# A change to a kernel

A Trainium2 kernel in raw Bass for eight cores. Each change is traced through the code before it is run; then its result is given, and at the end why.

## The inputs

From the reference program:

~~~python
kernel_name = 'mk_seq_postln_d1_jaxref_2048_cf7bdc'
def setup_inputs(seed: int = 0):
    np.random.seed(seed)
    _w = jnp.asarray
    def _L0_attn_setup():
        import jax, jax.numpy as jnp
        import numpy as np
        B, S, D = (2, 2048, 2048)
        H, HD = (16, 128)
        SCALE = 1.0 / np.sqrt(HD)
        key = jax.random.key(seed)
        ks = jax.random.split(key, 5)
        return {'Q_input': jax.random.normal(ks[0], (B, S, D), dtype=jnp.float32), 'Wq': jax.random.normal(ks[1], (D, H * HD), dtype=jnp.float32) * D ** (-0.5), 'Wk': jax.random.normal(ks[2], (D, HD), dtype=jnp.float32) * D ** (-0.5), 'Wv': jax.random.normal(ks[3], (D, HD), dtype=jnp.float32) * D ** (-0.5), 'Wo': jax.random.normal(ks[4], (H * HD, D), dtype=jnp.float32) * (H * HD) ** (-0.5)}
    _L0_attn_in = _L0_attn_setup()
    def _L0_ffn_setup():
        import jax, jax.numpy as jnp
        import numpy as np
        DIM_IN = 2048
        DIM_HIDDEN = 8192
        key = jax.random.key(seed)
        k_x, k_g, k_u, k_d = jax.random.split(key, 4)
        s_in = 1.0 / np.sqrt(DIM_IN)
        s_hid = 1.0 / np.sqrt(DIM_HIDDEN)
        x = jax.random.normal(k_x, (4, 2048, DIM_IN), dtype=jnp.float32)
        w_gate = jax.random.uniform(k_g, (DIM_HIDDEN, DIM_IN), jnp.float32, -s_in, s_in)
        w_up = jax.random.uniform(k_u, (DIM_HIDDEN, DIM_IN), jnp.float32, -s_in, s_in)
        w_down = jax.random.uniform(k_d, (DIM_IN, DIM_HIDDEN), jnp.float32, -s_hid, s_hid)
        return {'x': x, 'w_gate': w_gate, 'w_up': w_up, 'w_down': w_down}
    _L0_ffn_in = _L0_ffn_setup()
    _d = {
        "L0_attn_Q_input": _L0_attn_in["Q_input"],
        "L0_attn_Wq": _L0_attn_in["Wq"],
        "L0_attn_Wk": _L0_attn_in["Wk"],
        "L0_attn_Wv": _L0_attn_in["Wv"],
        "L0_attn_Wo": _L0_attn_in["Wo"],
        "L0_ffn_w_gate": _L0_ffn_in["w_gate"],
        "L0_ffn_w_up": _L0_ffn_in["w_up"],
        "L0_ffn_w_down": _L0_ffn_in["w_down"],
    }
    _x0 = _d["L0_attn_Q_input"]
    _d["L0_attn_Q_input"] = jax.random.normal(jax.random.fold_in(jax.random.key(seed), 1), (4, 4096, 2048), dtype=_x0.dtype)
    del _x0
    return _d
~~~

## The kernel

This version passes the check below.

~~~python
import numpy as np
import ml_dtypes
import concourse.bass as bass
import concourse.mybir as mybir
from contextlib import ExitStack
F32 = mybir.dt.float32
BF16 = mybir.dt.bfloat16
I32 = mybir.dt.int32
AF = mybir.ActivationFunctionType
ALU = mybir.AluOpType
AP = bass.AP
D = 2048
T = 2048
KT = 16
H = 16
NB = 4
NPAIR = 1024
PSLOT = 18
VW = 130
TR_AT = 5
Q3_AT = 7
RING = 4
NUNIT = 96
SCALE = float(1.0 / np.sqrt(128.0))
EPS = 1e-5
MAGIC = 1597463007.0
CHUNKS = [0, 4, 1, 5, 2, 6, 3, 7]
SEM_NAMES = [
    "d_id", "d_wkv", "d_wo",
    "d_wq0", "d_wq1", "d_wq2", "d_wq3", "d_wq4", "d_wq5", "d_wq6", "d_wq7",
    "d_xt00", "d_xt01", "d_xt10", "d_xt11", "d_xt20", "d_xt21",
    "d_x0", "d_x1", "d_y1f0", "d_y1f1", "d_y1b",
    "d_y1T0", "d_y1T1", "d_y1T2", "d_y1T3",
    "d_w0", "d_w1", "d_w2", "d_w3",
    "d_r20", "d_r21", "d_r22", "d_r23", "d_r24", "d_r25", "d_r26", "d_r27",
    "d_out0", "d_out1", "d_out2", "d_out3", "d_out4", "d_out5", "d_out6", "d_out7",
    "s_init", "s_k", "s_kf", "s_v", "s_vn", "s_q", "s_qf",
    "s_st", "s_exp", "s_pv", "s_rcp", "s_hn", "s_tr", "s_hoe",
    "s_wo", "s_r1v", "s_bn", "s_ag", "s_nw", "s_y1", "s_y1b",
    "s_gate", "s_up", "s_silu", "s_gated", "s_du", "s_down", "s_r2v",
    "s_bn2", "s_ag2", "s_rst2", "s_y2",
]
def wo_slot(gp):
    gg, o = divmod(gp - 267, 16)
    if gg < 0 or o == 15:
        return gg, ()
    return gg, (0, 1) if o == 0 else (o + 1,)
def last_pairs(gp):
    idx, p = divmod(gp, 16)
    if idx == 0 or p < 2:
        return (gp - 2,) if gp >= 2 else ()
    if p < Q3_AT:
        return ()
    k = 2 * (p - Q3_AT)
    if k > p - 2:
        return (gp - 2,)
    return tuple(idx * 16 + c for c in (k, k + 1) if c <= p - 2)
def build():
    nc = bass.Bass("TRN2", target_bir_lowering=False)
    xt_h = nc.dram_tensor("xt_h", [8 * 128, KT * 512], F32, kind="ExternalInput")
    xn_h = nc.dram_tensor("xn_h", [T, D], F32, kind="ExternalInput")
    wkv_h = nc.dram_tensor("wkv_h", [128, KT * 256], F32, kind="ExternalInput")
    wq_h = nc.dram_tensor("wq_h", [8 * 128, 2 * KT * 128], F32, kind="ExternalInput")
    wo_h = nc.dram_tensor("wo_h", [4 * 128, 4 * D], F32, kind="ExternalInput")
    wf_h = nc.dram_tensor("wf_h", [NUNIT * 128, 4096], F32, kind="ExternalInput")
    id_h = nc.dram_tensor("id_h", [128, 128], BF16, kind="ExternalInput")
    y1f_hbm = nc.dram_tensor("y1f_hbm", [T, D], F32, kind="Internal")
    y1b_hbm = nc.dram_tensor("y1b_hbm", [T, D], BF16, kind="Internal")
    y_h = nc.dram_tensor("y_h", [T, D], F32, kind="ExternalOutput")
    with ExitStack() as ctx:
        E = ctx.enter_context
        QHY = E(nc.sbuf_tensor("QHY", [128, 32768], BF16))
        WB = E(nc.sbuf_tensor("WB", [128, 32768], BF16))
        KV = E(nc.sbuf_tensor("KV", [128, 4096 + 32 * VW], BF16))
        PX = E(nc.sbuf_tensor("PX", [128, 28672], BF16))
        SR = E(nc.sbuf_tensor("SR", [128, 512], F32))
        RC = E(nc.sbuf_tensor("RC", [128, 512], F32))
        IDN = E(nc.sbuf_tensor("IDN", [128, 128], BF16))
        RCP = E(nc.sbuf_tensor("RCP", [128, 8], F32))
        BN1 = E(nc.sbuf_tensor("BN1", [128, 24], F32))
        MV1 = E(nc.sbuf_tensor("MV1", [128, 2], F32))
        BN2 = E(nc.sbuf_tensor("BN2", [128, 192], F32))
        MV2 = E(nc.sbuf_tensor("MV2", [128, 16], F32))
        RS1 = E(nc.sbuf_tensor("RS1", [128, 1], F32))
        RS2 = E(nc.sbuf_tensor("RS2", [128, 8], F32))
        NM2 = E(nc.sbuf_tensor("NM2", [128, 8], F32))
        NVE = E(nc.sbuf_tensor("NVE", [128, 8], F32))
        NTI = E(nc.sbuf_tensor("NTI", [128, 8], I32))
        NTT = E(nc.sbuf_tensor("NTT", [128, 8], F32))
        stA = E(nc.psum_tensor("stA", [128, 1024], F32))
        stB = E(nc.psum_tensor("stB", [128, 1024], F32))
        ho0 = E(nc.psum_tensor("ho0", [128, 512], F32))
        ho1 = E(nc.psum_tensor("ho1", [128, 512], F32))
        hoC = E(nc.psum_tensor("hoC", [128, 512], F32))
        wop = E(nc.psum_tensor("wop", [128, 512], F32))
        S = {n: E(nc.semaphore(n)) for n in SEM_NAMES}
        PXf = PX[:, :].bitcast(F32)
        WBf = WB[:, :].bitcast(F32)
        st2 = (stA, stB)
        ho2 = (ho0, ho1)
        bank = (stA[:, 0:512], stA[:, 512:1024], stB[:, 0:512], stB[:, 512:1024],
                ho0[:, :], ho1[:, :], hoC[:, :], wop[:, :])
        hn = (SR[:, :].bitcast(BF16)[:, 0:512], RC[:, :].bitcast(BF16)[:, 0:512])
        hoCb = hoC[:, :].bitcast(BF16)
        silub = (SR[:, :], RC[:, :])
        def xc(slot, i):
            return PX[:, slot * 8192 + i * 512: slot * 8192 + (i + 1) * 512]
        def wkv(i, v):
            return PX[:, 24576 + i * 256 + v * 128: 24576 + i * 256 + (v + 1) * 128]
        def wq(f, i):
            return WB[:, f * 2048 + i * 128: f * 2048 + (i + 1) * 128]
        def wo(f, a, b):
            return WB[:, f * 2048 + a: f * 2048 + b]
        def qhy(f, a, b):
            return QHY[:, f * 2048 + a: f * 2048 + b]
        def kt_ap(t):
            return KV[:, t * 128:(t + 1) * 128]
        def vn_ap(t):
            return KV[:, 4096 + t * VW: 4096 + t * VW + 129]
        def pt_ap(gp, sub, qt):
            a = (gp % PSLOT) * 1024 + sub * 512 + qt * 128
            return PX[:, a:a + 128]
        def r1(row, a, b):
            o = 9216 + (row % 2) * 2048
            return PXf[:, o + a:o + b]
        Y1B = PX[:, 26624:28672]
        def unit(n, a, b):
            o = (n % RING) * 4096
            return PX[:, o + a:o + b]
        def gated(j, a, b):
            if j < 8:
                return KV[:, j * 1024 + a: j * 1024 + b]
            return PX[:, 18432 + (j - 8) * 1024 + a: 18432 + (j - 8) * 1024 + b]
        def r2(tt, a, b):
            return WBf[:, tt * 2048 + a: tt * 2048 + b]
        block = E(nc.Block())
        @block.gpsimd
        def _(e):
            e.dma_start(PX[:, 24576:28672], wkv_h[:, :]).then_inc(S["d_wkv"], 16)
            for ci, c in enumerate(CHUNKS):
                slot = ci % 3
                if ci >= 3:
                    if CHUNKS[ci - 3] < 4:
                        e.wait_ge(S["s_q"], 16 * (CHUNKS[ci - 3] + 1))
                    else:
                        e.wait_ge(S["s_v"], ci - 2)
                for hf in range(2):
                    e.dma_start(PX[:, slot * 8192 + hf * 4096: slot * 8192 + (hf + 1) * 4096],
                                xt_h[c * 128:(c + 1) * 128, hf * 4096:(hf + 1) * 4096]
                                ).then_inc(S["d_xt%d%d" % (slot, hf)], 16)
                if ci == 0:
                    for j in range(8):
                        e.dma_start(WB[:, j * 4096:(j + 1) * 4096],
                                    wq_h[j * 128:(j + 1) * 128, :]).then_inc(S["d_wq%d" % j], 16)
            e.wait_ge(S["s_q"], 64)
            for j in range(4):
                e.dma_start(WB[:, j * 8192:(j + 1) * 8192],
                            wo_h[j * 128:(j + 1) * 128, :]).then_inc(S["d_wo"], 16)
            for n in range(2 * NUNIT):
                if n == 0:
                    e.wait_ge(S["s_pv"], NPAIR)
                if n >= RING:
                    qq, r = divmod(n - RING, 24)
                    if r < 16:
                        e.wait_ge(S["s_up"], (qq * 16 + r + 1) * 2)
                    elif r % 2 == 0:
                        e.wait_ge(S["s_du"], qq * 4 + (r - 16) // 2 + 1)
                    else:
                        e.wait_ge(S["s_down"], (qq * 4 + (r - 16) // 2 + 1) * 8)
                u = n % NUNIT
                e.dma_start(unit(n, 0, 4096), wf_h[u * 128:(u + 1) * 128, :]
                            ).then_inc(S["d_w%d" % (n % RING)], 16)
        @block.sync
        def _(e):
            e.dma_start(IDN[:, :], id_h[:, :]).then_inc(S["d_id"], 16)
            e.wait_ge(S["s_v"], 8)
            for row in range(2):
                e.dma_start(r1(row, 0, 2048), xn_h[row * 128:(row + 1) * 128, :]
                            ).then_inc(S["d_x%d" % row], 16)
            for row in range(16):
                e.wait_ge(S["s_y1"], row + 1)
                e.dma_start(y1f_hbm[row * 128:(row + 1) * 128, :], r1(row, 0, 2048)
                            ).then_inc(S["d_y1f%d" % (row % 2)], 16)
                e.wait_ge(S["s_y1b"], row + 1)
                e.dma_start(y1b_hbm[row * 128:(row + 1) * 128, :], Y1B
                            ).then_inc(S["d_y1b"], 16)
                e.wait_ge(S["d_y1f%d" % (row % 2)], 16 * (row // 2 + 1))
                if row + 2 < 16:
                    e.dma_start(r1(row, 0, 2048), xn_h[(row + 2) * 128:(row + 3) * 128, :]
                                ).then_inc(S["d_x%d" % (row % 2)], 16)
                if row % 4 == 3:
                    b = row // 4
                    e.wait_ge(S["d_y1b"], 16 * (row + 1))
                    for i in range(KT):
                        e.dma_start(qhy(i, b * 512, (b + 1) * 512),
                                    y1b_hbm[b * 512:(b + 1) * 512, i * 128:(i + 1) * 128],
                                    transpose=True).then_inc(S["d_y1T%d" % b], 16)
            e.wait_ge(S["s_wo"], 48 + 16)
            for tt in range(8):
                e.dma_start(r2(tt, 0, 2048), y1f_hbm[tt * 128:(tt + 1) * 128, :]
                            ).then_inc(S["d_r2%d" % tt], 16)
            for tt in range(8):
                e.wait_ge(S["s_y2"], tt + 1)
                e.dma_start(y_h[tt * 128:(tt + 1) * 128, :], r2(tt, 0, 2048)
                            ).then_inc(S["d_out%d" % tt], 16)
            for tt in range(8):
                e.wait_ge(S["d_out%d" % tt], 16)
                e.dma_start(r2(tt, 0, 2048), y1f_hbm[(8 + tt) * 128:(9 + tt) * 128, :]
                            ).then_inc(S["d_r2%d" % tt], 16)
            for tt in range(8):
                e.wait_ge(S["s_y2"], 8 + tt + 1)
                e.dma_start(y_h[(8 + tt) * 128:(9 + tt) * 128, :], r2(tt, 0, 2048)
                            ).then_inc(S["d_out%d" % tt], 16)
            for tt in range(8):
                e.wait_ge(S["d_out%d" % tt], 32)
        @block.tensor
        def _(e):
            e.wait_ge(S["d_wkv"], 16)
            e.wait_ge(S["d_id"], 16)
            for ci, c in enumerate(CHUNKS):
                slot = ci % 3
                if ci >= 1:
                    e.wait_ge(S["s_kf"], ci)
                for i in range(KT):
                    if i % 8 == 0:
                        e.wait_ge(S["d_xt%d%d" % (slot, i // 8)], 16 * (ci // 3 + 1))
                    mm = e.matmul(ho0[:, :], wkv(i, 0), xc(slot, i),
                                  start=(i == 0), stop=(i == KT - 1))
                mm.then_inc(S["s_k"], 1)
                if ci >= 1:
                    e.wait_ge(S["s_vn"], ci)
                for i in range(KT):
                    for j in range(4):
                        mm = e.matmul(ho1[:, j * 128:(j + 1) * 128],
                                      xc(slot, i)[:, j * 128:(j + 1) * 128], wkv(i, 1),
                                      start=(i == 0 and j == 0), stop=(i == KT - 1),
                                      skip_group_check=True)
                mm.then_inc(S["s_v"], 1)
                if c < 4:
                    for f in range(16):
                        gq = c * 16 + f
                        if c == 0 and f % 2 == 0:
                            e.wait_ge(S["d_wq%d" % (f // 2)], 16)
                        if gq >= 4:
                            e.wait_ge(S["s_qf"], gq - 3)
                        for i in range(KT):
                            mm = e.matmul(bank[gq % 4], wq(f, i), xc(slot, i),
                                          start=(i == 0), stop=(i == KT - 1))
                        mm.then_inc(S["s_q"], 1)
            e.wait_ge(S["s_kf"], 8)
            e.wait_ge(S["s_vn"], 8)
            e.wait_ge(S["s_qf"], 64)
            e.wait_ge(S["s_init"], 1)
            def pv_main(gp):
                idx, p = divmod(gp, 16)
                if p == 0 and idx >= 2:
                    e.wait_ge(S["s_hn"], 2 * (idx - 1))
                for sub in range(2):
                    t = 2 * p + sub
                    for qt in range(3):
                        e.matmul(ho2[idx % 2][:, qt * 129:(qt + 1) * 129],
                                 pt_ap(gp, sub, qt), vn_ap(t),
                                 start=(t == 0 and qt == 0), stop=(t == 31),
                                 skip_group_check=True)
            def pv_last(gp):
                idx, p = divmod(gp, 16)
                if p == 0 and idx >= 1:
                    e.wait_ge(S["s_hoe"], idx)
                for sub in range(2):
                    t = 2 * p + sub
                    mm = e.matmul(hoC[:, 0:129], pt_ap(gp, sub, 3), vn_ap(t),
                                  start=(t == 0), stop=(t == 31))
                mm.then_inc(S["s_pv"], 1)
            def transposes(idx):
                e.wait_ge(S["s_hn"], 2 * (idx + 1))
                for j in range(4):
                    tr = e.transpose(hoCb[:, j * 128:(j + 1) * 128],
                                     hn[idx % 2][:, j * 128:(j + 1) * 128], IDN[:, :])
                tr.then_inc(S["s_tr"], 1)
            def wo_mm(gg, f):
                row, dc = divmod(gg, 4)
                if f == 0:
                    if gg == 0:
                        e.wait_ge(S["d_wo"], 64)
                    if gg % 16 == 0:
                        e.wait_ge(S["s_hoe"], gg + 16)
                    if gg >= 1:
                        e.wait_ge(S["s_r1v"], gg)
                mm = e.matmul(wop[:, :], qhy(f, row * 128, (row + 1) * 128),
                              wo(f, dc * 512, (dc + 1) * 512),
                              start=(f == 0), stop=(f == 15))
                if f == 15:
                    mm.then_inc(S["s_wo"], 1)
            for gp in range(NPAIR):
                idx, p = divmod(gp, 16)
                b, h = divmod(idx, 16)
                if gp >= 2:
                    e.wait_ge(S["s_exp"], gp - 1)
                for sub in range(2):
                    t = 2 * p + sub
                    mm = e.matmul(st2[p % 2][:, sub * 512:(sub + 1) * 512], kt_ap(t),
                                  qhy(h, b * 512, (b + 1) * 512), start=True, stop=True)
                mm.then_inc(S["s_st"], 1)
                if gp >= 2:
                    pv_main(gp - 2)
                for g3 in last_pairs(gp):
                    pv_last(g3)
                if p == TR_AT and idx >= 1:
                    transposes(idx - 1)
                gg, fs = wo_slot(gp)
                for f in fs:
                    wo_mm(gg, f)
            for gp in (NPAIR - 2, NPAIR - 1):
                e.wait_ge(S["s_exp"], gp + 1)
                pv_main(gp)
                for g3 in last_pairs(gp + 2):
                    pv_last(g3)
            for f in range(6, 16):
                wo_mm(47, f)
            e.wait_ge(S["s_hoe"], 63)
            for qt in range(4):
                for f in range(16):
                    if qt == 0 and f == 3:
                        transposes(63)
                    if qt == 0 and f == 15:
                        e.wait_ge(S["s_hoe"], 64)
                    for dc in range(4):
                        bk = (qt % 2) * 4 + dc
                        if f == 0 and qt == 1 and bk == 7:
                            e.wait_ge(S["s_r1v"], 48)
                        if f == 0 and qt >= 2:
                            e.wait_ge(S["s_r1v"], 48 + (qt - 2) * 4 + dc + 1)
                        mm = e.matmul(bank[bk],
                                      qhy(f, 1536 + qt * 128, 1536 + (qt + 1) * 128),
                                      wo(f, dc * 512, (dc + 1) * 512),
                                      start=(f == 0), stop=(f == 15))
                        if f == 15:
                            mm.then_inc(S["s_wo"], 1)
            for blk in range(2):
                e.wait_ge(S["d_y1T%d" % (2 * blk)], 256)
                e.wait_ge(S["d_y1T%d" % (2 * blk + 1)], 256)
                for q in range(4):
                    qq = blk * 4 + q
                    for j in range(16):
                        n = qq * 24 + j
                        e.wait_ge(S["d_w%d" % (n % RING)], 16 * (n // RING + 1))
                        for tc in range(2):
                            pi = (qq * 16 + j) * 2 + tc
                            pr = pi % 4
                            if j < 2:
                                if qq == 0:
                                    e.wait_ge(S["s_r1v"], 48 + (12 if pr < 2 else 16))
                                else:
                                    e.wait_ge(S["s_r2v"], (qq - 1) * 32 + 24 + 2 * pr + 2)
                            else:
                                e.wait_ge(S["s_gated"], pi - 3)
                            ta = blk * 1024 + tc * 512
                            for i in range(KT):
                                mm = e.matmul(bank[2 * pr], unit(n, i * 128, (i + 1) * 128),
                                              qhy(i, ta, ta + 512),
                                              start=(i == 0), stop=(i == KT - 1))
                            mm.then_inc(S["s_gate"], 1)
                            for i in range(KT):
                                mm = e.matmul(bank[2 * pr + 1],
                                              unit(n, 2048 + i * 128, 2048 + (i + 1) * 128),
                                              qhy(i, ta, ta + 512),
                                              start=(i == 0), stop=(i == KT - 1))
                            mm.then_inc(S["s_up"], 1)
                    for dc in range(4):
                        for u in range(2):
                            n = qq * 24 + 16 + dc * 2 + u
                            e.wait_ge(S["d_w%d" % (n % RING)], 16 * (n // RING + 1))
                            if dc == 0:
                                e.wait_ge(S["s_gated"], qq * 32 + 16 * (u + 1))
                            for tt in range(8):
                                if u == 0:
                                    if dc == 0:
                                        e.wait_ge(S["s_gated"], qq * 32 + 28 + tt // 2 + 1)
                                    else:
                                        e.wait_ge(S["s_r2v"], (qq * 4 + dc - 1) * 8 + tt + 1)
                                for hh in range(8):
                                    mm = e.matmul(bank[tt],
                                                  gated(u * 8 + hh, tt * 128, (tt + 1) * 128),
                                                  unit(n, hh * 512, (hh + 1) * 512),
                                                  start=(u == 0 and hh == 0),
                                                  stop=(u == 1 and hh == 7))
                                if u == 1:
                                    mm.then_inc(S["s_down"], 1)
                                elif tt == 7:
                                    mm.then_inc(S["s_du"], 1)
        @block.scalar
        def _(e):
            for gp in range(NPAIR):
                idx, p = divmod(gp, 16)
                e.wait_ge(S["s_st"], gp + 1)
                if gp >= PSLOT:
                    e.wait_ge(S["s_pv"], gp - PSLOT + 1)
                e.activation(PX[:, (gp % PSLOT) * 1024:(gp % PSLOT + 1) * 1024], st2[p % 2][:, :],
                             AF.Exp, scale=SCALE).then_inc(S["s_exp"], 1)
            e.wait_ge(S["s_hoe"], 64)
            for blk in range(2):
                for pl in range(128):
                    pi = blk * 128 + pl
                    e.wait_ge(S["s_gate"], pi + 1)
                    if pi >= 2:
                        e.wait_ge(S["s_gated"], pi - 1)
                    e.activation(silub[pi % 2], bank[2 * (pi % 4)], AF.Silu
                                 ).then_inc(S["s_silu"], 1)
                for tt in range(8):
                    if tt % 4 == 0:
                        e.wait_ge(S["s_rst2"], blk * 2 + tt // 4 + 1)
                    e.activation(r2(tt, 0, 2048), r2(tt, 0, 2048), AF.Identity,
                                 scale=RS2[:, tt:tt + 1], bias=NM2[:, tt:tt + 1]
                                 ).then_inc(S["s_y2"], 1)
        @block.vector
        def _(e):
            e.memset(AP(KV, 4096 + 128, [[4096 + 32 * VW, 128], [VW, 32]]), 1.0
                     ).then_inc(S["s_init"], 1)
            nw = [0]
            def newton(var, y, n):
                ve, ti, t = NVE[:, 0:n], NTI[:, 0:n], NTT[:, 0:n]
                e.tensor_scalar(ve, var, EPS, None, ALU.add).then_inc(S["s_nw"], 1)
                nw[0] += 1
                e.wait_ge(S["s_nw"], nw[0])
                e.tensor_scalar(ti, ve.bitcast(I32), 1, None, ALU.logical_shift_right
                                ).then_inc(S["s_nw"], 1)
                nw[0] += 1
                e.wait_ge(S["s_nw"], nw[0])
                e.tensor_scalar(y.bitcast(I32), ti, -1.0, MAGIC, ALU.mult, ALU.add
                                ).then_inc(S["s_nw"], 1)
                nw[0] += 1
                for _ in range(4):
                    e.wait_ge(S["s_nw"], nw[0])
                    e.tensor_tensor(t, y, y, ALU.mult).then_inc(S["s_nw"], 1)
                    nw[0] += 1
                    e.wait_ge(S["s_nw"], nw[0])
                    e.scalar_tensor_tensor(t, t, -0.5, ve, ALU.mult, ALU.mult
                                           ).then_inc(S["s_nw"], 1)
                    nw[0] += 1
                    e.wait_ge(S["s_nw"], nw[0])
                    e.scalar_tensor_tensor(y, t, 1.5, y, ALU.add, ALU.mult
                                           ).then_inc(S["s_nw"], 1)
                    nw[0] += 1
                e.wait_ge(S["s_nw"], nw[0])
            for ci, c in enumerate(CHUNKS):
                e.wait_ge(S["s_k"], ci + 1)
                e.tensor_copy(KV[:, c * 512:(c + 1) * 512], ho0[:, :]).then_inc(S["s_kf"], 1)
                e.wait_ge(S["s_v"], ci + 1)
                e.tensor_copy(AP(KV, 4096 + 4 * c * VW, [[4096 + 32 * VW, 128], [VW, 4], [1, 128]]),
                              AP(ho1, 0, [[512, 128], [128, 4], [1, 128]])
                              ).then_inc(S["s_vn"], 1)
                if c < 4:
                    for f in range(16):
                        gq = c * 16 + f
                        e.wait_ge(S["s_q"], gq + 1)
                        e.tensor_copy(qhy(f, c * 512, (c + 1) * 512), bank[gq % 4]
                                      ).then_inc(S["s_qf"], 1)
            def ln_row(row):
                e.wait_ge(S["s_bn"], 4 * (row + 1))
                if row >= 1:
                    e.wait_ge(S["s_y1"], row)
                e.bn_aggr(MV1[:, :], BN1[:, :]).then_inc(S["s_ag"], 1)
                e.wait_ge(S["s_ag"], row + 1)
                newton(MV1[:, 1:2], RS1[:, :], 1)
                e.tensor_scalar(r1(row, 0, 2048), r1(row, 0, 2048), MV1[:, 0:1], RS1[:, :],
                                ALU.subtract, ALU.mult).then_inc(S["s_y1"], 1)
                if row >= 1:
                    e.wait_ge(S["d_y1b"], 16 * row)
                e.wait_ge(S["s_y1"], row + 1)
                e.tensor_copy(Y1B, r1(row, 0, 2048)).then_inc(S["s_y1b"], 1)
            def wo_evac(gg):
                row, dc = divmod(gg, 4)
                e.wait_ge(S["s_wo"], gg + 1)
                if dc == 0:
                    e.wait_ge(S["d_x%d" % (row % 2)], 16 * (row // 2 + 1))
                a = r1(row, dc * 512, (dc + 1) * 512)
                e.tensor_tensor(a, wop[:, :], a, ALU.add).then_inc(S["s_r1v"], 1)
                e.wait_ge(S["s_r1v"], gg + 1)
                e.bn_stats(BN1[:, dc * 6:(dc + 1) * 6], a).then_inc(S["s_bn"], 1)
                if dc == 3:
                    ln_row(row)
            def ho_norm(idx):
                r0 = 4 * (idx % 2)
                ho = ho2[idx % 2]
                e.wait_ge(S["s_pv"], 16 * (idx + 1))
                e.reciprocal(RCP[:, r0 + 3:r0 + 4], hoC[:, 128:129]).then_inc(S["s_rcp"], 1)
                e.reciprocal(RCP[:, r0:r0 + 3], AP(ho, 128, [[512, 128], [129, 3]])
                             ).then_inc(S["s_rcp"], 1)
                if idx >= 2:
                    e.wait_ge(S["s_tr"], idx - 1)
                e.wait_ge(S["s_rcp"], 2 * idx + 1)
                e.tensor_scalar(hn[idx % 2][:, 384:512], hoC[:, 0:128],
                                RCP[:, r0 + 3:r0 + 4], None, ALU.mult).then_inc(S["s_hn"], 1)
                e.wait_ge(S["s_rcp"], 2 * idx + 2)
                e.tensor_tensor(hn[idx % 2][:, 0:384].rearrange("p (a b) -> p a b", a=3),
                                AP(ho, 0, [[512, 128], [129, 3], [1, 128]]),
                                AP(RCP, r0, [[8, 128], [1, 3], [0, 128]]),
                                ALU.mult).then_inc(S["s_hn"], 1)
            def ho_back(idx):
                b, h = divmod(idx, 16)
                e.wait_ge(S["s_tr"], idx + 1)
                e.tensor_copy(qhy(h, b * 512, (b + 1) * 512), hoCb[:, 0:512]
                              ).then_inc(S["s_hoe"], 1)
            for gp in range(NPAIR):
                idx, p = divmod(gp, 16)
                b, h = divmod(idx, 16)
                if p == 2 and idx >= 1:
                    ho_norm(idx - 1)
                if p == TR_AT and idx >= 1:
                    ho_back(idx - 1)
                gg, fs = wo_slot(gp)
                if fs and fs[-1] == 15:
                    wo_evac(gg)
            ho_norm(63)
            wo_evac(47)
            ho_back(63)
            for qt in range(4):
                row = 12 + qt
                for dc in range(4):
                    g = qt * 4 + dc
                    e.wait_ge(S["s_wo"], 48 + g + 1)
                    if dc == 0:
                        e.wait_ge(S["d_x%d" % (row % 2)], 16 * (row // 2 + 1))
                    a = r1(row, dc * 512, (dc + 1) * 512)
                    e.tensor_tensor(a, bank[(qt % 2) * 4 + dc], a, ALU.add
                                    ).then_inc(S["s_r1v"], 1)
                    e.wait_ge(S["s_r1v"], 48 + g + 1)
                    e.bn_stats(BN1[:, dc * 6:(dc + 1) * 6], a).then_inc(S["s_bn"], 1)
                ln_row(row)
            for blk in range(2):
                for q in range(4):
                    qq = blk * 4 + q
                    if qq >= 1:
                        e.wait_ge(S["s_down"], qq * 32)
                    for j in range(16):
                        for tc in range(2):
                            pi = (qq * 16 + j) * 2 + tc
                            e.wait_ge(S["s_silu"], pi + 1)
                            e.wait_ge(S["s_up"], pi + 1)
                            if pi == 16:
                                e.wait_ge(S["d_y1f0"], 16 * 8)
                                e.wait_ge(S["d_y1f1"], 16 * 8)
                                e.wait_ge(S["s_y1b"], 16)
                            e.tensor_tensor(gated(j, tc * 512, (tc + 1) * 512), silub[pi % 2],
                                            bank[2 * (pi % 4) + 1], ALU.mult
                                            ).then_inc(S["s_gated"], 1)
                    for dc in range(4):
                        for tt in range(8):
                            dn = (qq * 4 + dc) * 8 + tt
                            e.wait_ge(S["s_down"], dn + 1)
                            if q == 0 and dc == 0:
                                e.wait_ge(S["d_r2%d" % tt], 16 * (blk + 1))
                            a = r2(tt, dc * 512, (dc + 1) * 512)
                            e.tensor_tensor(a, bank[tt], a, ALU.add).then_inc(S["s_r2v"], 1)
                            if q == 3:
                                e.wait_ge(S["s_r2v"], dn + 1)
                                o = (tt * 4 + dc) * 6
                                e.bn_stats(BN2[:, o:o + 6], a).then_inc(S["s_bn2"], 1)
                            if q == 3 and dc == 3:
                                e.wait_ge(S["s_bn2"], blk * 32 + 24 + tt + 1)
                                e.bn_aggr(MV2[:, 2 * tt:2 * tt + 2], BN2[:, tt * 24:(tt + 1) * 24]
                                          ).then_inc(S["s_ag2"], 1)
                            if q == 3 and dc == 3 and tt % 4 == 3:
                                e.wait_ge(S["s_ag2"], blk * 8 + tt + 1)
                                t0 = tt - 3
                                mean = AP(MV2, 2 * t0, [[16, 128], [2, 4]])
                                var = AP(MV2, 2 * t0 + 1, [[16, 128], [2, 4]])
                                newton(var, RS2[:, t0:t0 + 4], 4)
                                e.scalar_tensor_tensor(NM2[:, t0:t0 + 4], mean, -1.0,
                                                       RS2[:, t0:t0 + 4], ALU.mult, ALU.mult
                                                       ).then_inc(S["s_rst2"], 1)
    return nc
def tile_pm(w):
    R, C = w.shape
    n = R // 128
    return np.ascontiguousarray(w.reshape(n, 128, C).transpose(1, 0, 2).reshape(128, n * C))
def make_core_inputs(wq, wk, wv, wo, wg, wu, wd):
    out = {}
    kv = np.stack([wk.reshape(KT, 128, 128), wv.reshape(KT, 128, 128)], axis=2)
    out["wkv_h"] = np.ascontiguousarray(kv.transpose(1, 0, 2, 3).reshape(128, KT * 256))
    out["wq_h"] = np.ascontiguousarray(
        wq.reshape(KT, 128, 8, 2, 128).transpose(2, 1, 3, 0, 4).reshape(8 * 128, 2 * KT * 128))
    out["wo_h"] = np.ascontiguousarray(
        wo.reshape(4, 4, 128, D).transpose(0, 2, 1, 3).reshape(4 * 128, 4 * D))
    gu = np.stack([wg.reshape(4, 16, 128, KT, 128), wu.reshape(4, 16, 128, KT, 128)], axis=2)
    gu = gu.transpose(0, 1, 5, 2, 4, 3).reshape(4, 16, 128, 4096)
    dn = wd.reshape(4, 512, 4, 2, 8, 128).transpose(2, 0, 3, 5, 4, 1).reshape(4, 8, 128, 4096)
    out["wf_h"] = np.ascontiguousarray(
        np.concatenate([gu, dn], axis=1).reshape(NUNIT * 128, 4096))
    out["id_h"] = np.eye(128, dtype=ml_dtypes.bfloat16)
    return out
def make_xt(xb, half):
    other = 1 - half
    xperm = np.concatenate([xb[half * 2048:(half + 1) * 2048],
                            xb[other * 2048:(other + 1) * 2048]], axis=0)
    return np.ascontiguousarray(
        xperm.reshape(8, 512, KT, 128).transpose(0, 3, 2, 1).reshape(8 * 128, KT * 512))
def kernel(L0_attn_Q_input, L0_attn_Wq, L0_attn_Wk, L0_attn_Wv, L0_attn_Wo,
           L0_ffn_w_gate, L0_ffn_w_up, L0_ffn_w_down):
    from concourse.bass_utils import run_bass_kernel_spmd
    x = np.ascontiguousarray(np.asarray(L0_attn_Q_input, dtype=np.float32))
    wq = np.ascontiguousarray(np.asarray(L0_attn_Wq, dtype=np.float32))
    wk = np.ascontiguousarray(np.asarray(L0_attn_Wk, dtype=np.float32))
    wv = np.ascontiguousarray(np.asarray(L0_attn_Wv, dtype=np.float32))
    wo = np.ascontiguousarray(np.asarray(L0_attn_Wo, dtype=np.float32))
    wg = np.ascontiguousarray(np.asarray(L0_ffn_w_gate, dtype=np.float32))
    wu = np.ascontiguousarray(np.asarray(L0_ffn_w_up, dtype=np.float32))
    wd = np.ascontiguousarray(np.asarray(L0_ffn_w_down, dtype=np.float32))
    shared = make_core_inputs(wq, wk, wv, wo, wg, wu, wd)
    in_maps = []
    for core in range(8):
        b, half = core // 2, core % 2
        m = dict(shared)
        m["xt_h"] = make_xt(x[b], half)
        m["xn_h"] = np.ascontiguousarray(x[b, half * 2048:(half + 1) * 2048])
        in_maps.append(m)
    nc = build()
    res = run_bass_kernel_spmd(nc, in_maps, core_ids=list(range(8)))
    out = np.empty((4, 4096, 2048), dtype=np.float32)
    for core in range(8):
        b, half = core // 2, core % 2
        out[b, half * 2048:(half + 1) * 2048] = np.asarray(
            res.results[core]["y_h"], dtype=np.float32)
    return out
~~~

## The check

Each version is built for the chip and then run in the instruction-level simulator with its race detector on. The run must end, and the outputs must be finite and agree with the reference within bounds. A version can fail by a data race, a semaphore race, a deadlock, NaN or inf, wrong values, a read of memory that it has not written, or a refusal by the build. The simulator fills memory that was never written with NaN and refuses most reads of bytes that still belong to an earlier tile.

## Change 1, to the kernel above

~~~diff
--- before.py
+++ after.py
@@ -1,5 +1,4 @@
 import numpy as np
-import ml_dtypes
 import concourse.bass as bass
 import concourse.mybir as mybir
 from contextlib import ExitStack
@@ -17,8 +16,7 @@
 NPAIR = 1024
 PSLOT = 18
 VW = 130
-TR_AT = 5
-Q3_AT = 7
+Q3_AT = 5
 RING = 4
 NUNIT = 96
 SCALE = float(1.0 / np.sqrt(128.0))
@@ -26,7 +24,7 @@
 MAGIC = 1597463007.0
 CHUNKS = [0, 4, 1, 5, 2, 6, 3, 7]
 SEM_NAMES = [
-    "d_id", "d_wkv", "d_wo",
+    "d_hn0", "d_hn1", "d_ht", "d_hl", "d_wkv", "d_wo",
     "d_wq0", "d_wq1", "d_wq2", "d_wq3", "d_wq4", "d_wq5", "d_wq6", "d_wq7",
     "d_xt00", "d_xt01", "d_xt10", "d_xt11", "d_xt20", "d_xt21",
     "d_x0", "d_x1", "d_y1f0", "d_y1f1", "d_y1b",
@@ -35,7 +33,7 @@
     "d_r20", "d_r21", "d_r22", "d_r23", "d_r24", "d_r25", "d_r26", "d_r27",
     "d_out0", "d_out1", "d_out2", "d_out3", "d_out4", "d_out5", "d_out6", "d_out7",
     "s_init", "s_k", "s_kf", "s_v", "s_vn", "s_q", "s_qf",
-    "s_st", "s_exp", "s_pv", "s_rcp", "s_hn", "s_tr", "s_hoe",
+    "s_st", "s_exp", "s_pv", "s_rcp", "s_hn",
     "s_wo", "s_r1v", "s_bn", "s_ag", "s_nw", "s_y1", "s_y1b",
     "s_gate", "s_up", "s_silu", "s_gated", "s_du", "s_down", "s_r2v",
     "s_bn2", "s_ag2", "s_rst2", "s_y2",
@@ -63,7 +61,7 @@
     wq_h = nc.dram_tensor("wq_h", [8 * 128, 2 * KT * 128], F32, kind="ExternalInput")
     wo_h = nc.dram_tensor("wo_h", [4 * 128, 4 * D], F32, kind="ExternalInput")
     wf_h = nc.dram_tensor("wf_h", [NUNIT * 128, 4096], F32, kind="ExternalInput")
-    id_h = nc.dram_tensor("id_h", [128, 128], BF16, kind="ExternalInput")
+    ho_hbm = nc.dram_tensor("ho_hbm", [64 * 512, 128], BF16, kind="Internal")
     y1f_hbm = nc.dram_tensor("y1f_hbm", [T, D], F32, kind="Internal")
     y1b_hbm = nc.dram_tensor("y1b_hbm", [T, D], BF16, kind="Internal")
     y_h = nc.dram_tensor("y_h", [T, D], F32, kind="ExternalOutput")
@@ -75,7 +73,6 @@
         PX = E(nc.sbuf_tensor("PX", [128, 28672], BF16))
         SR = E(nc.sbuf_tensor("SR", [128, 512], F32))
         RC = E(nc.sbuf_tensor("RC", [128, 512], F32))
-        IDN = E(nc.sbuf_tensor("IDN", [128, 128], BF16))
         RCP = E(nc.sbuf_tensor("RCP", [128, 8], F32))
         BN1 = E(nc.sbuf_tensor("BN1", [128, 24], F32))
         MV1 = E(nc.sbuf_tensor("MV1", [128, 2], F32))
@@ -101,7 +98,6 @@
         bank = (stA[:, 0:512], stA[:, 512:1024], stB[:, 0:512], stB[:, 512:1024],
                 ho0[:, :], ho1[:, :], hoC[:, :], wop[:, :])
         hn = (SR[:, :].bitcast(BF16)[:, 0:512], RC[:, :].bitcast(BF16)[:, 0:512])
-        hoCb = hoC[:, :].bitcast(BF16)
         silub = (SR[:, :], RC[:, :])
         def xc(slot, i):
             return PX[:, slot * 8192 + i * 512: slot * 8192 + (i + 1) * 512]
@@ -156,6 +152,11 @@
             for j in range(4):
                 e.dma_start(WB[:, j * 8192:(j + 1) * 8192],
                             wo_h[j * 128:(j + 1) * 128, :]).then_inc(S["d_wo"], 16)
+            for idx in range(64):
+                e.wait_ge(S["s_hn"], 2 * (idx + 1))
+                e.dma_start(AP(ho_hbm, idx * 65536, [[128, 128], [16384, 4], [1, 128]]),
+                            hn[idx % 2].rearrange("p (a b) -> p a b", a=4)
+                            ).then_inc(S["d_hn%d" % (idx % 2)], 16)
             for n in range(2 * NUNIT):
                 if n == 0:
                     e.wait_ge(S["s_pv"], NPAIR)
@@ -172,12 +173,24 @@
                             ).then_inc(S["d_w%d" % (n % RING)], 16)
         @block.sync
         def _(e):
-            e.dma_start(IDN[:, :], id_h[:, :]).then_inc(S["d_id"], 16)
+            def turn_heads(lo, hi):
+                for idx in range(lo, hi):
+                    b, h = divmod(idx, 16)
+                    e.wait_ge(S["d_hn%d" % (idx % 2)], 16 * (idx // 2 + 1))
+                    e.dma_start(qhy(h, b * 512, (b + 1) * 512),
+                                ho_hbm[idx * 512:(idx + 1) * 512, :],
+                                transpose=True).then_inc(S["d_ht" if h < 15 else "d_hl"], 16)
             e.wait_ge(S["s_v"], 8)
             for row in range(2):
                 e.dma_start(r1(row, 0, 2048), xn_h[row * 128:(row + 1) * 128, :]
                             ).then_inc(S["d_x%d" % row], 16)
             for row in range(16):
+                if row == 0:
+                    turn_heads(0, 21)
+                elif row < 11:
+                    turn_heads(17 + 4 * row, 21 + 4 * row)
+                elif row == 11:
+                    turn_heads(61, 64)
                 e.wait_ge(S["s_y1"], row + 1)
                 e.dma_start(y1f_hbm[row * 128:(row + 1) * 128, :], r1(row, 0, 2048)
                             ).then_inc(S["d_y1f%d" % (row % 2)], 16)
@@ -216,7 +229,6 @@
         @block.tensor
         def _(e):
             e.wait_ge(S["d_wkv"], 16)
-            e.wait_ge(S["d_id"], 16)
             for ci, c in enumerate(CHUNKS):
                 slot = ci % 3
                 if ci >= 1:
@@ -265,27 +277,23 @@
             def pv_last(gp):
                 idx, p = divmod(gp, 16)
                 if p == 0 and idx >= 1:
-                    e.wait_ge(S["s_hoe"], idx)
+                    e.wait_ge(S["s_hn"], 2 * idx)
                 for sub in range(2):
                     t = 2 * p + sub
                     mm = e.matmul(hoC[:, 0:129], pt_ap(gp, sub, 3), vn_ap(t),
                                   start=(t == 0), stop=(t == 31))
                 mm.then_inc(S["s_pv"], 1)
-            def transposes(idx):
-                e.wait_ge(S["s_hn"], 2 * (idx + 1))
-                for j in range(4):
-                    tr = e.transpose(hoCb[:, j * 128:(j + 1) * 128],
-                                     hn[idx % 2][:, j * 128:(j + 1) * 128], IDN[:, :])
-                tr.then_inc(S["s_tr"], 1)
             def wo_mm(gg, f):
                 row, dc = divmod(gg, 4)
                 if f == 0:
                     if gg == 0:
                         e.wait_ge(S["d_wo"], 64)
                     if gg % 16 == 0:
-                        e.wait_ge(S["s_hoe"], gg + 16)
+                        e.wait_ge(S["d_ht"], 15 * (gg + 16))
                     if gg >= 1:
                         e.wait_ge(S["s_r1v"], gg)
+                if f == 15 and gg % 16 == 0:
+                    e.wait_ge(S["d_hl"], gg + 16)
                 mm = e.matmul(wop[:, :], qhy(f, row * 128, (row + 1) * 128),
                               wo(f, dc * 512, (dc + 1) * 512),
                               start=(f == 0), stop=(f == 15))
@@ -305,8 +313,6 @@
                     pv_main(gp - 2)
                 for g3 in last_pairs(gp):
                     pv_last(g3)
-                if p == TR_AT and idx >= 1:
-                    transposes(idx - 1)
                 gg, fs = wo_slot(gp)
                 for f in fs:
                     wo_mm(gg, f)
@@ -317,13 +323,11 @@
                     pv_last(g3)
             for f in range(6, 16):
                 wo_mm(47, f)
-            e.wait_ge(S["s_hoe"], 63)
+            e.wait_ge(S["d_ht"], 16 * 60)
             for qt in range(4):
                 for f in range(16):
-                    if qt == 0 and f == 3:
-                        transposes(63)
                     if qt == 0 and f == 15:
-                        e.wait_ge(S["s_hoe"], 64)
+                        e.wait_ge(S["d_hl"], 16 * 4)
                     for dc in range(4):
                         bk = (qt % 2) * 4 + dc
                         if f == 0 and qt == 1 and bk == 7:
@@ -397,7 +401,8 @@
                     e.wait_ge(S["s_pv"], gp - PSLOT + 1)
                 e.activation(PX[:, (gp % PSLOT) * 1024:(gp % PSLOT + 1) * 1024], st2[p % 2][:, :],
                              AF.Exp, scale=SCALE).then_inc(S["s_exp"], 1)
-            e.wait_ge(S["s_hoe"], 64)
+            e.wait_ge(S["d_hn0"], 16 * 32)
+            e.wait_ge(S["d_hn1"], 16 * 32)
             for blk in range(2):
                 for pl in range(128):
                     pi = blk * 128 + pl
@@ -487,7 +492,7 @@
                 e.reciprocal(RCP[:, r0:r0 + 3], AP(ho, 128, [[512, 128], [129, 3]])
                              ).then_inc(S["s_rcp"], 1)
                 if idx >= 2:
-                    e.wait_ge(S["s_tr"], idx - 1)
+                    e.wait_ge(S["d_hn%d" % (idx % 2)], 16 * (idx // 2))
                 e.wait_ge(S["s_rcp"], 2 * idx + 1)
                 e.tensor_scalar(hn[idx % 2][:, 384:512], hoC[:, 0:128],
                                 RCP[:, r0 + 3:r0 + 4], None, ALU.mult).then_inc(S["s_hn"], 1)
@@ -496,24 +501,16 @@
                                 AP(ho, 0, [[512, 128], [129, 3], [1, 128]]),
                                 AP(RCP, r0, [[8, 128], [1, 3], [0, 128]]),
                                 ALU.mult).then_inc(S["s_hn"], 1)
-            def ho_back(idx):
-                b, h = divmod(idx, 16)
-                e.wait_ge(S["s_tr"], idx + 1)
-                e.tensor_copy(qhy(h, b * 512, (b + 1) * 512), hoCb[:, 0:512]
-                              ).then_inc(S["s_hoe"], 1)
             for gp in range(NPAIR):
                 idx, p = divmod(gp, 16)
                 b, h = divmod(idx, 16)
                 if p == 2 and idx >= 1:
                     ho_norm(idx - 1)
-                if p == TR_AT and idx >= 1:
-                    ho_back(idx - 1)
                 gg, fs = wo_slot(gp)
                 if fs and fs[-1] == 15:
                     wo_evac(gg)
             ho_norm(63)
             wo_evac(47)
-            ho_back(63)
             for qt in range(4):
                 row = 12 + qt
                 for dc in range(4):
@@ -587,7 +584,6 @@
     dn = wd.reshape(4, 512, 4, 2, 8, 128).transpose(2, 0, 3, 5, 4, 1).reshape(4, 8, 128, 4096)
     out["wf_h"] = np.ascontiguousarray(
         np.concatenate([gu, dn], axis=1).reshape(NUNIT * 128, 4096))
-    out["id_h"] = np.eye(128, dtype=ml_dtypes.bfloat16)
     return out
 def make_xt(xb, half):
     other = 1 - half
~~~

### Trace

1. The hunks, in order.
 - Imports and constants: `ml_dtypes` and `TR_AT` go; `Q3_AT` 7 to 5.
 - Semaphores: `d_id`, `s_tr`, `s_hoe` go; `d_hn0`, `d_hn1`, `d_ht`, `d_hl` come.
 - DRAM: `id_h` goes; `ho_hbm` [32768, 128] BF16 comes. SBUF: `IDN` goes, and so does the view `hoCb`.
 - gpsimd: 64 stores `hn` to `ho_hbm`, placed between the `wo` loads and the FFN units.
 - sync: `turn_heads`, transposing DMAs `ho_hbm` to `qhy`, interleaved with the row loop.
 - tensor: `d_id` wait and PE transposes go; `pv_last` waits on `s_hn`; `wo_mm` and the tail wait on `d_ht`/`d_hl`.
 - scalar: `s_hoe` 64 becomes `d_hn0`, `d_hn1` 512.
 - vector: `ho_norm` waits on `d_hn`; `ho_back` goes. Host: `id_h` goes.

2. Leftover names. `IDN`, `hoCb`, `TR_AT`, `s_tr` and `s_hoe` were used in the load on sync, `transposes`, `ho_back`, the gp loops of tensor and vector, `pv_last`, `wo_mm`, the PE tail, scalar and `ho_norm`; each is deleted or replaced. `ml_dtypes` was used only for `id_h`. Nothing dangles.

3. Does `Q3_AT = 5` still give each pair once? For idx >= 1: p=0,1 give the previous head's 14, 15; p=2..4 nothing; p=5 gives 0,1; p=6 gives 2,3; p=7 gives 4,5; p=8 has k=6, and c=7 exceeds 6, so only 6; p=9 has k=8 > 7, so gp-2, which is 7; then one per step up to 13 at p=15. Every pair occurs once and in order, each after its `pv_main`. The backlog is shorter than before, so the 18-slot wait `gp - PSLOT + 1` in scalar is met no later.

4. hoC reuse. `pv_last` at p=0 runs at gp = 16·idx+5 and waits `s_hn` 2·idx. `ho_norm(idx-1)` needs `s_pv` 16·idx, which the PE reaches at gp 16·idx+1. Both hoC readers (the reciprocal, awaited through `s_rcp`, and the `tensor_scalar`) are finished at that count. No PE write meets a Vector read in that bank, and no cycle forms there.

5. Layout of the store. `hn` holds query qt·128+p on partition p, columns qt·128+d. The AP `[[128,128],[16384,4],[1,128]]` at idx·65536 puts it at row idx·512 + qt·128 + p, column d. The transposing read of 512 rows by 128 columns gives [128 d, 512 q] in `qhy(h, b*512, ...)`, which is what `ho_back` left. The operands are BF16 on both sides, so there is no cast. The SBUF side takes its partitions from dim 0, with later steps inside the row.

6. Is the transpose legal? The Trainium skill's DMA page requires HWDGE, an SBUF destination, 2-byte dtype, a partition dimension in multiples of 16 and 32-byte alignment. It is issued on sync with 512 by 128 BF16; the destination offset h·4096+b·1024 bytes within QHY is a multiple of 32. The page also warns of two transposing streams in flight; here all transposes, `y1T` included, come from SP, one stream.

7. hn reuse. gpsimd waits `s_hn` 2(idx+1), covering both Vector writes. Vector, before writing `hn[idx%2]`, waits `d_hn` 16·(idx//2): idx=2 wants 16 (store 0), idx=3 wants 16 on `d_hn1` (store 1), idx=63 wants 496 (store 61). Does one semaphore per slot keep counts unambiguous? Store idx+2 follows `s_hn` 2(idx+3), which follows Vector's wait for store idx in full, so only one store per semaphore is in flight. Sync's wait 16·(idx//2+1) is therefore met only by stores through idx.

8. ho_hbm read after write. `turn_heads` waits the full count of that store, which the DMA page gives as landed data. Regions per idx are disjoint.

9. qhy write after read. The transposed write of head idx follows `d_hn`, `s_hn` and `s_pv` 16(idx+1); the score matmuls reading that Q are earlier on the PE, whose matmuls complete in program order. Other heads and blocks are different columns.

10. `d_ht` counts. Block 0 heads 0..14 give 15·16 = 240, and `15 * (gg + 16)` is 240, 480, 720 for gg=0, 16, 32; the tail is 960. Several transposes share `d_ht`: can head 16's increment fill the 240? The wait is on the PE at gp 267 (idx 16, p 11). Head 16's store needs `s_pv` 272, whose `pv_last(271)` is issued at gp 273, after the wait. For gg=16 at gp 523, head 32 needs `s_pv` 528; for gg=32 at gp 779, head 48 needs 784. So each wait counts exactly its heads, as a total.

11. `d_hl`. Heads 15, 31, 47, 63 give 16 each; `gg + 16` is 16, 32, 48 at f=15 (gp 281, 537, 793), tail 64. Head 31's normalisation is far behind gp 281. f=15 is the only reader of head h=15, so f=0..14 need `d_ht` alone.

12. Does sync deadlock between heads and rows? Row 0 turns heads 0..20; head 20 is normalised at gp 338. Vector reaches 338 after `wo_evac(3)` at gp 329, whose `ln_row(0)` waits on no row store. In general, row r turns through 20+4r, normalised at gp 338+64r, while `ln_row(r)` is at 329+64r and needs only row r-1's `d_y1b`. The refill for row r+2, awaited at gp 409+64r, is issued in row r. No cycle.

13. PE waits against that order. At gp 523 the PE needs heads 16..30. Row 3 turns 29, 30, 31, 32 in order; 30 and 31 are issued before sync stops on 32, which the PE has not finished. Row 3 opens after row 2's stores, whose evacuation is at gp 457. At gp 779 row 7 turns 45, 46, 47, 48; row 6 needs gp 713. The suspicion that head 32 blocks gg=16 closes on the order inside `turn_heads`.

14. The end. Row 11 turns 61, 62, 63 before waiting `s_y1` 12. Vector runs `ho_norm(63)` before `wo_evac(47)`, so head 63's store does not depend on row 11. Row 11 opens on row 10's stores (gp 969). The PE then sees `d_ht` 960 and `d_hl` 64. Row 12's residual was reloaded in row 10 and row 13's in row 11.

15. Banks in the tail. qt=1 uses ho0, ho1, hoC and wop. `s_hoe` 64 used to protect the first three; `d_hl` 64 follows `d_hn1`, then `s_hn` 128, so `ho_norm(63)` has read ho1 and hoC, and 62 has read ho0. wop keeps `s_r1v` 48.

16. y1T over the heads. Block b's `y1T` follows `s_y1b`, hence `s_wo` of its last row, hence the PE's waits on `d_ht` and `d_hl`; neither a write-write nor a read-write overlap is left open.

17. SR/RC handed to silu. Scalar waits 16·32 on each parity: 32 stores each, all hn reads done. The FFN units on gpsimd now start after the last `s_hn`, still behind `s_pv` 1024; nothing earlier than the FFN consumes them.

18. Weighing. No fault was found. The riskiest new access is the transposed write into `qhy` read by `wo_mm` under a semaphore shared by many DMAs. It is closed by `e.wait_ge(S["d_ht"], 15 * (gg + 16))` with the next block's head held back by `s_pv`. The remaining doubt is a builder rule on the new DMA patterns; forecast is a pass.

Verdict before the run: it passes the check (chance of passing: 88 in 100).

### Result

The version passed the check. It also gave the right result on a Trainium2 chip.

## Why change 1 passed

A near version failed with a semaphore race:

~~~text
SemaphoreRace: PE (I-5681) waits for semaphore $102 d_ht >= 240, which can be met by SP (I-596) (incremented it to 16), SP (I-598) (incremented it to 32), SP (I-600) (incremented it to 48), SP (I-602) (incremented it to 64), SP (I-604) (incremented it to 80), SP (I-606) (incremented it to 96), SP (I-608) (incremented it to 112), SP (I-610) (incremented it to 128), SP (I-612) (incremented it to 144), SP (I-614) (incremented it to 160), SP (I-616) (incremented it to 176), SP (I-618) (incremented it to 192), SP (I-620) (incremented it to 208), SP (I-622) (incremented it to 224), SP (I-624) (incremented it to 240) and also by SP (I-598) (incremented it to 32), SP (I-600) (incremented it to 48),  [cut]
~~~

From that version to this one:

~~~diff
--- before.py
+++ after.py
@@ -25,5 +25,5 @@
 CHUNKS = [0, 4, 1, 5, 2, 6, 3, 7]
 SEM_NAMES = [
-    "d_hn0", "d_hn1", "d_ht", "d_wkv", "d_wo",
+    "d_hn0", "d_hn1", "d_ht", "d_hl", "d_wkv", "d_wo",
     "d_wq0", "d_wq1", "d_wq2", "d_wq3", "d_wq4", "d_wq5", "d_wq6", "d_wq7",
     "d_xt00", "d_xt01", "d_xt10", "d_xt11", "d_xt20", "d_xt21",
@@ -180,5 +180,5 @@
                     e.dma_start(qhy(h, b * 512, (b + 1) * 512),
                                 ho_hbm[idx * 512:(idx + 1) * 512, :],
-                                transpose=True).then_inc(S["d_ht"], 16)
+                                transpose=True).then_inc(S["d_ht" if h < 15 else "d_hl"], 16)
             e.wait_ge(S["s_v"], 8)
             for row in range(2):
@@ -290,9 +290,9 @@
                         e.wait_ge(S["d_wo"], 64)
                     if gg % 16 == 0:
-                        e.wait_ge(S["d_ht"], 16 * (gg + 15))
+                        e.wait_ge(S["d_ht"], 15 * (gg + 16))
                     if gg >= 1:
                         e.wait_ge(S["s_r1v"], gg)
                 if f == 15 and gg % 16 == 0:
-                    e.wait_ge(S["d_ht"], 16 * (gg + 16))
+                    e.wait_ge(S["d_hl"], gg + 16)
                 mm = e.matmul(wop[:, :], qhy(f, row * 128, (row + 1) * 128),
                               wo(f, dc * 512, (dc + 1) * 512),
@@ -324,9 +324,9 @@
             for f in range(6, 16):
                 wo_mm(47, f)
-            e.wait_ge(S["d_ht"], 16 * 63)
+            e.wait_ge(S["d_ht"], 16 * 60)
             for qt in range(4):
                 for f in range(16):
                     if qt == 0 and f == 15:
-                        e.wait_ge(S["d_ht"], 16 * 64)
+                        e.wait_ge(S["d_hl"], 16 * 4)
                     for dc in range(4):
                         bk = (qt % 2) * 4 + dc
~~~

The weakest place was the PE wait for the first 15 turned heads of a block, because transposing DMAs all count on one semaphore while the next one may be in flight.

The rule is on the Trainium skill's DMA page: completion is not in order, and two DMAs in flight on one semaphore can meet a wait meant for the earlier one.

In the near version every head raised `d_ht`, and `wo_mm` waited for `16 * (gg + 15)`, 240 at `gg` 0. That wait is met at gp 267, but `ho_norm(15)` stands at gp 258, so head 15's transpose may already run. The message lists I-596 to I-624, 15 increments reaching 240, and a second set starting at I-598. The list is cut, but a set without I-596 needs one more increment to reach 240. Only head 15's can be issued before this wait passes, since head 16's follows `s_pv` 272, which the PE reaches after it.

Here `S["d_ht" if h < 15 else "d_hl"]` takes head 15 off the count, and `15 * (gg + 16)` is still 240. The next `d_ht` head, 16, needs `s_pv` 272, which the PE reaches at gp 273, after the wait. The same holds at gp 523 and 779; the tail's 960 is every `d_ht` increment. `d_hl` has one head per block, far apart.

The earlier kernel used `s_hoe`, raised by Vector copies, so no DMA count was involved.

The trace in hindsight.

Step 10 decided it. It asked whether another head's increment could fill the 240, and closed it with head 16's need for `s_pv` 272, reached at gp 273 against the wait at gp 267. Step 11 closed the `d_hl` side. Recounted: 240, 480, 720 and 960 for `d_ht`; 16, 32, 48 and 64 for `d_hl`; gp 267, 523, 779 and 281, 537, 793. All agree.

Step 18's open doubt, a builder rule on the new DMA patterns, is settled by the build. The chip run gave the right result with these transposes. The near version on a chip: not run.

To carry over. To carry over: when a wait on a shared DMA semaphore means "these DMAs are done", check whether a later DMA on that semaphore can be issued before the wait passes; if it can, it must be counted in the wait too, or be ordered after the increments that the wait counts, or count elsewhere or be held back by the waiter, the last two as head 15 and head 16 are here.
